# Softmax denominators inverted once per head from a compact DRAM read, with the normalising multiply moved to GpSimd in the routing phase

A Trainium2 kernel in raw Bass, reviewed for correctness before it was run.

## The reference

~~~python
import numpy as np
import jax
import jax.numpy as jnp
def _softmax(x, axis=-1):
    return jax.nn.softmax(x, axis=axis)
def _gelu(x):
    return jax.nn.gelu(x, approximate=True)
def _silu(x):
    return jax.nn.silu(x)
def _sigmoid(x):
    return jax.nn.sigmoid(x)
def _layernorm(x, axis=-1, eps=1e-05):
    m = jnp.mean(x, axis=axis, keepdims=True)
    v = jnp.var(x, axis=axis, keepdims=True)
    return (x - m) / jnp.sqrt(v + eps)
def _scatter_add(tgt, idx, src, axis=0):
    return tgt.at[idx].add(src)
def _segment_sum(src, seg, n):
    return jax.ops.segment_sum(src, seg, n)
kernel_name = 'mk_adaln_d1_jaxref_r4_48d38d'
def setup_inputs(seed: int=0):
    np.random.seed(seed)
    _w = jnp.asarray
    def _L0_attn_setup():
        import jax, jax.numpy as jnp
        import numpy as np
        B, S, D_IN = (4, 512, 256)
        EMBED, HEADS = (256, 16)
        HEAD_DIM = EMBED // HEADS
        key = jax.random.key(seed)
        k1, k2, k3 = jax.random.split(key, 3)
        x = jax.random.normal(k1, (B, S, D_IN), dtype=jnp.float32)
        lim_qkv = float(np.sqrt(6.0 / (D_IN + 3 * EMBED)))
        lim_o = float(np.sqrt(6.0 / (EMBED + EMBED)))
        w_qkv = jax.random.uniform(k2, (3 * EMBED, D_IN), minval=-lim_qkv, maxval=lim_qkv, dtype=jnp.float32)
        b_qkv = jnp.zeros((3 * EMBED,), dtype=jnp.float32)
        w_o = jax.random.uniform(k3, (EMBED, EMBED), minval=-lim_o, maxval=lim_o, dtype=jnp.float32)
        b_o = jnp.zeros((EMBED,), dtype=jnp.float32)
        return {'x': x, 'w_qkv': w_qkv, 'b_qkv': b_qkv, 'w_o': w_o, 'b_o': b_o}
    _L0_attn_in = _L0_attn_setup()
    def _L0_ffn_setup():
        import jax, jax.numpy as jnp
        import numpy as np
        H = 256
        I = 128
        E = 32
        TOP_K = 6
        N_GROUP = 8
        TOPK_GROUP = 4
        SCALE = 2.5
        N_SHARED = 2
        SI = I * N_SHARED
        B, S = (2, 256)
        key = jax.random.key(seed)
        ks = jax.random.split(key, 8)
        x = jax.random.normal(ks[0], (B, S, H), jnp.float32)
        gate_weight = jax.random.normal(ks[1], (E, H), jnp.float32) * 0.02
        e_score_correction_bias = jax.random.normal(ks[2], (E,), jnp.float32) * 0.01
        experts_gate_up = jax.random.normal(ks[3], (E, 2 * I, H), jnp.float32) * 0.02
        experts_down = jax.random.normal(ks[4], (E, H, I), jnp.float32) * 0.02
        shared_gate_w = jax.random.normal(ks[5], (SI, H), jnp.float32) * 0.02
        shared_up_w = jax.random.normal(ks[6], (SI, H), jnp.float32) * 0.02
        shared_down_w = jax.random.normal(ks[7], (H, SI), jnp.float32) * 0.02
        return {'x': x, 'gate_weight': gate_weight, 'e_score_correction_bias': e_score_correction_bias, 'experts_gate_up': experts_gate_up, 'experts_down': experts_down, 'shared_gate_w': shared_gate_w, 'shared_up_w': shared_up_w, 'shared_down_w': shared_down_w}
    _L0_ffn_in = _L0_ffn_setup()
    _L0_c = _w((lambda *s: np.random.randn(*s).astype(np.float32) * 0.05)(4, 256))
    _L0_wmod = _w((lambda *s: np.random.randn(*s).astype(np.float32) * 0.05)(256, 6 * 256) * 256 ** (-0.5))
    _d = {'L0_attn_x': _L0_attn_in['x'], 'L0_attn_w_qkv': _L0_attn_in['w_qkv'], 'L0_attn_b_qkv': _L0_attn_in['b_qkv'], 'L0_attn_w_o': _L0_attn_in['w_o'], 'L0_attn_b_o': _L0_attn_in['b_o'], 'L0_ffn_gate_weight': _L0_ffn_in['gate_weight'], 'L0_ffn_e_score_correction_bias': _L0_ffn_in['e_score_correction_bias'], 'L0_ffn_experts_gate_up': _L0_ffn_in['experts_gate_up'], 'L0_ffn_experts_down': _L0_ffn_in['experts_down'], 'L0_ffn_shared_gate_w': _L0_ffn_in['shared_gate_w'], 'L0_ffn_shared_up_w': _L0_ffn_in['shared_up_w'], 'L0_ffn_shared_down_w': _L0_ffn_in['shared_down_w'], 'L0_c': _L0_c, 'L0_wmod': _L0_wmod}
    _x0 = _d['L0_attn_x']
    _d['L0_attn_x'] = jax.random.normal(jax.random.fold_in(jax.random.key(seed), 1), (4, 1024, 256), dtype=_x0.dtype)
    del _x0
    return _d
def reference(L0_attn_x, L0_attn_w_qkv, L0_attn_b_qkv, L0_attn_w_o, L0_attn_b_o, L0_ffn_gate_weight, L0_ffn_e_score_correction_bias, L0_ffn_experts_gate_up, L0_ffn_experts_down, L0_ffn_shared_gate_w, L0_ffn_shared_up_w, L0_ffn_shared_down_w, L0_c, L0_wmod):
    def _L0_attn_ref(x, w_qkv, b_qkv, w_o, b_o):
        import jax, jax.numpy as jnp
        import numpy as np
        B, S, D_IN = (4, 512, 256)
        EMBED, HEADS = (256, 16)
        HEAD_DIM = EMBED // HEADS
        b, s, _ = x.shape
        qkv = jnp.einsum('bsi,oi->bso', x, w_qkv) + b_qkv
        qkv = qkv.reshape(b, s, HEADS, 3 * HEAD_DIM).transpose(0, 2, 1, 3)
        q, k, v = jnp.split(qkv, 3, axis=-1)
        scale = 1.0 / jnp.sqrt(jnp.float32(HEAD_DIM))
        attn = jnp.einsum('bhqd,bhkd->bhqk', q, k) * scale
        attn = jax.nn.softmax(attn, axis=-1)
        vals = jnp.einsum('bhqk,bhkd->bhqd', attn, v)
        vals = vals.reshape(b, s, EMBED)
        out = jnp.einsum('bse,oe->bso', vals, w_o) + b_o
        return out
    def _L0_ffn_ref(x, gate_weight, e_score_correction_bias, experts_gate_up, experts_down, shared_gate_w, shared_up_w, shared_down_w):
        import jax, jax.numpy as jnp
        import numpy as np
        H = 256
        I = 128
        E = 32
        TOP_K = 6
        N_GROUP = 8
        TOPK_GROUP = 4
        SCALE = 2.5
        N_SHARED = 2
        SI = I * N_SHARED
        B, S = (2, 256)
        b, s, h = x.shape
        xf = x.reshape(-1, h)
        T = xf.shape[0]
        logits = xf.astype(jnp.float32) @ gate_weight.astype(jnp.float32).T
        scores = jax.nn.sigmoid(logits)
        sfc = scores + e_score_correction_bias[None, :]
        gs = E // N_GROUP
        group_scores = sfc.reshape(T, N_GROUP, gs).max(axis=-1)
        _, gidx = jax.lax.top_k(group_scores, TOPK_GROUP)
        gmask = jnp.zeros((T, N_GROUP), bool).at[jnp.arange(T)[:, None], gidx].set(True)
        smask = jnp.repeat(gmask, gs, axis=1)
        masked = jnp.where(smask, sfc, 0.0)
        _, topk_idx = jax.lax.top_k(masked, TOP_K)
        tw = jnp.take_along_axis(scores, topk_idx, axis=1)
        tw = tw / (tw.sum(-1, keepdims=True) + 1e-20)
        tw = (tw * SCALE).astype(xf.dtype)
        combine = jnp.zeros((T, E), xf.dtype).at[jnp.arange(T)[:, None], topk_idx].add(tw)
        def expert_step(acc, inp):
            gu, dn, c = inp
            g = xf @ gu[:I].T
            u = xf @ gu[I:].T
            o = jax.nn.silu(g) * u @ dn.T
            return (acc + c[:, None] * o, None)
        routed, _ = jax.lax.scan(expert_step, jnp.zeros_like(xf), (experts_gate_up, experts_down, combine.T))
        sh = jax.nn.silu(xf @ shared_gate_w.T) * (xf @ shared_up_w.T)
        shared_out = sh @ shared_down_w.T
        return (routed + shared_out).reshape(b, s, h)
    x = L0_attn_x
    mod = (_silu(L0_c) @ L0_wmod).reshape(L0_c.shape[0], 6, 1, -1)
    sa, ca, ga, sb, cb, gb = (mod[:, 0], mod[:, 1], mod[:, 2], mod[:, 3], mod[:, 4], mod[:, 5])
    ga = (2 * (ga >= 0) - 1) * jnp.maximum(jnp.abs(ga), 0.25)
    gb = (2 * (gb >= 0) - 1) * jnp.maximum(jnp.abs(gb), 0.25)
    h = _layernorm(x, axis=-1) * (1 + ca) + sa
    x = x + ga * _L0_attn_ref(h, L0_attn_w_qkv, L0_attn_b_qkv, L0_attn_w_o, L0_attn_b_o)
    h = _layernorm(x, axis=-1) * (1 + cb) + sb
    x = x + gb * _L0_ffn_ref(h, L0_ffn_gate_weight, L0_ffn_e_score_correction_bias, L0_ffn_experts_gate_up, L0_ffn_experts_down, L0_ffn_shared_gate_w, L0_ffn_shared_up_w, L0_ffn_shared_down_w)
    return x
_drawn_inputs = setup_inputs
def setup_inputs(seed=0):
    import zlib
    import numpy as np
    out = dict(_drawn_inputs(seed))
    spreads = {'L0_attn_b_qkv': (0.0, 0.312), 'L0_attn_b_o': (0.0, 0.314)}
    factors = {'L0_attn_w_qkv': 4.29,
     'L0_ffn_gate_weight': 8.0,
     'L0_ffn_e_score_correction_bias': 8.0,
     'L0_ffn_experts_gate_up': 8.0,
     'L0_ffn_experts_down': 8.0,
     'L0_ffn_shared_gate_w': 8.0,
     'L0_ffn_shared_up_w': 8.0,
     'L0_ffn_shared_down_w': 8.0}
    for name, (base, spread) in spreads.items():
        noise = np.random.default_rng([zlib.crc32(name.encode()), seed]).standard_normal(out[name].shape)
        drawn = base * np.exp(spread * noise) if base else spread * noise
        out[name] = jnp.asarray(drawn.astype(out[name].dtype))
    for name, factor in factors.items():
        out[name] = (out[name] * factor).astype(out[name].dtype)
    return out
~~~

## The kernel before

This version passed the check below.

Parts that the change does not touch are left out, as marked.

~~~python
from contextlib import ExitStack
import concourse.bass as bass
from concourse import mybir
from concourse.alu_op_type import AluOpType as ALU
ACT = mybir.ActivationFunctionType
F32 = mybir.dt.float32
BF16 = mybir.dt.bfloat16
I32 = mybir.dt.int32
AX = mybir.AxisListType
P = 128
B, S, D = 4, 1024, 256
H, HD = 16, 16
T = B * S
KC = D // P
CH = 512
TPC = CH // P
CPB = S // CH
LN_EPS = 1e-5
HG = 4
NG = H // HG
KT = S // P
QROWS = 6 * HD
Q_PART = (0, 0, 0, 1, 1, 2)
K_PART = (0, 1, 2, 0, 1, 0)
HI, MID, LO = range(3)
E, TOPK = 32, 6
GROUPS, TOPG = 8, 4
EPG = E // GROUPS
INTER = 128
SHARED = 256
ROUTED_SCALE = 2.5
WORD = 4
EBITS = 5
TILES = (T * TOPK - E) // P + E
CAP = T + P
LIST_ROWS = E * CAP + E * P
ROW = D + E
RES_ROWS = T * TOPK + 2 * E * P
SA, CA, GA, SB_, CB, GB = range(6)
# ... lines 40 to 44 left out
class Chain:
# ... lines 46 to 52 left out
    def loop(self, first, end, links, body):
# ... lines 54 to 58 left out
        self.count = start + (end - first) * links
def mean_and_variance(nc, chain, mean, var, diff, stats, varied):
    even, odd = stats[:, :, 1], stats[:, :, 4]
    nc.vector.tensor_tensor(mean, even, odd, ALU.add)
# ... lines 63 to 67 left out
    nc.vector.scalar_tensor_tensor(out=var, in0=diff, scalar=0.25, in1=var, op0=ALU.mult,
                                   op1=ALU.add).then_inc(varied, 1)
def inverse_deviation(nc, chain, out, scratch, std, var):
    chain.link(nc.vector.reciprocal(out, std))
    chain.link(nc.vector.tensor_tensor(scratch, out, out, ALU.mult))
# ... lines 73 to 75 left out
def setup_phase(nc, env):
    with ExitStack() as ctx:
        def sb(name, shape, dt):
            return ctx.enter_context(nc.sbuf_tensor(name, shape, dt))
# ... lines 80 to 85 left out
        psC = ctx.enter_context(nc.psum_tensor("psC", [P, 4, KC, B], F32))
        psB = ctx.enter_context(nc.psum_tensor("psB", [P, 4, 512], F32))
# ... lines 88 to 93 left out
        def _(sp):
# ... lines 95 to 97 left out
            sp.dma_start(env.bqk[:], env.bqk_d).then_inc(loads, 16)
            sp.dma_start(env.bv_bc[:], env.bv_d.to_broadcast([P, D])).then_inc(loads, 16)
            sp.wait_ge(loads, 16 * n_loads)
        @block.gpsimd
        def _(pool):
            nc.gpsimd.memset(env.ident[:], 0.0).then_inc(zero, 1)
            pool.wait_ge(zero, 1)
            nc.gpsimd.affine_select(out=env.ident[:], in_=env.ident[:], compare_op=ALU.not_equal, fill=1.0, base=0,
                                    pattern=[[-1, P]], channel_multiplier=1).then_inc(zero, 1)
            pool.wait_ge(zero, 2)
        @block.scalar
        def _(act):
# ... lines 110 to 137 left out
        def _(pe):
            pe.wait_ge(silu, 1)
            for n, kind in enumerate((SA, CA, SB_, CB)):
                for m in range(KC):
                    for k in range(KC):
                        last = nc.tensor.matmul(psC[:, n, m], wmod_sb[:, k, kind * D + m * P:kind * D + m * P + P],
                                                scT[:, k], start=(k == 0), stop=(k == KC - 1))
            last.then_inc(chan, 1)
            pe.wait_ge(rep, 1)
            for n in range(2 * B):
# ... lines 148 to 155 left out
def projection_phase(nc, env):
    NCH = B * CPB
    QKT = 2 * KC
    with ExitStack() as ctx:
        def sb(name, shape, dt):
            return ctx.enter_context(nc.sbuf_tensor(name, shape, dt))
# ... lines 162 to 175 left out
        psT = ctx.enter_context(nc.psum_tensor("psT", [P, KC, CH], F32))
        psQK = ctx.enter_context(nc.psum_tensor("psQK", [P, QKT, CH], F32))
        psV = ctx.enter_context(nc.psum_tensor("psV", [P, 2, 2, D], F32))
# ... lines 179 to 192 left out
        def _(sp):
# ... lines 194 to 196 left out
            def store(c, b, u):
# ... lines 198 to 202 left out
                for g in range(NG):
                    sp.dma_start(env.v_d[bass.ds(b, 1), g, :, u * TPC:(u + 1) * TPC].rearrange("o p k n -> (o p) k n"),
                                 vst[:, u, :, g * HG:(g + 1) * HG, :].rearrange("p i h n -> p i (h n)")
                                 ).then_inc(v_stored[u], 16)
            def body(b, last):
                for u in range(CPB):
                    c = b * CPB + u
# ... lines 210 to 220 left out
        def _(dve):
            LN_LINKS = 8
            def norm(c, b, u):
# ... lines 224 to 232 left out
                for i in range(TPC):
                    ins = nc.vector.tensor_scalar(xhat[:, u, i], xin[:, u, i], mean[:, u, i:i + 1], rstd[:, u, i:i + 1],
                                                  ALU.subtract, ALU.mult)
                ins.then_inc(normed, 1)
            def split(c, j):
                dve.wait_ge(p0_ok, QKT * c + j + 1)
                nc.vector.tensor_tensor(rest[:, j], full[:, j], parts[:, j, HI], ALU.subtract).then_inc(r_ok, 1)
            def split_last(c, j):
                dve.wait_ge(p1_ok, QKT * c + j + 1)
                nc.vector.tensor_tensor(parts[:, j, LO], rest[:, j], parts[:, j, MID], ALU.subtract).then_inc(p2_ok, 1)
            def values(c, b, u):
                for n in range(2):
                    dve.wait_ge(v_done, 2 * c + n + 1)
                    if n == 0:
                        wait(dve, v_stored[u], 16 * NG * b)
                    nc.vector.tensor_tensor(
                        vst[:, u, 2 * n:2 * n + 2, :, 0:HD], psV[:, n].rearrange("p i (h d) -> p i h d", h=H),
                        env.bv_bc[:].rearrange("p (h d) -> p h d", h=H).unsqueeze(1).to_broadcast([P, 2, H, HD]),
                        ALU.add).then_inc(v_ok, 1)
            def body(b, last):
                for u in range(CPB):
                    c = b * CPB + u
# ... lines 255 to 261 left out
                    values(c, b, u)
            nc.vector.memset(vst[:, :, :, :, HD:2 * HD], 1.0).then_inc(ones_ok, 1)
            dve.wait_ge(ones_ok, 1)
            norm(0, 0, 0)
            over_batches(dve, body)
        @block.scalar
        def _(act):
# ... lines 269 to 284 left out
            def second(c, j):
                act.wait_ge(r_ok, QKT * c + j + 1)
                nc.scalar.activation(parts[:, j, MID], rest[:, j], ACT.Copy).then_inc(p1_ok, 1)
            def body(b, last):
                for u in range(CPB):
                    c = b * CPB + u
# ... lines 291 to 303 left out
        def _(pe):
# ... lines 305 to 312 left out
            def queries_keys(c, u):
                pe.wait_ge(modulated, KC * (c + 1))
                for j in range(QKT):
# ... lines 316 to 319 left out
                    mm.then_inc(qk_done, 1)
            def values(c, u):
                for n in range(2):
                    wait(pe, v_ok, 2 * (c - 1) + n + 1)
# ... lines 324 to 327 left out
                    mm.then_inc(v_done, 1)
            def body(b, last):
                for u in range(CPB):
                    c = b * CPB + u
# ... lines 332 to 337 left out
def attention_phase(nc, env):
    QH = S // 512
    STEPS = QH * KT
    UNITS = HG * (S // P) * 2
    UNIT_STEPS = 14
    RING = 3
    LOADS = 13
    NGR = B * NG
    with ExitStack() as ctx:
        def sb(name, shape, dt):
            return ctx.enter_context(nc.sbuf_tensor(name, shape, dt))
        qa = [sb(f"q_rows{g}", [QROWS + 1, HG, S], BF16) for g in range(NG)]
        ka = [sb(f"k_rows{g}", [QROWS + 1, HG, S], BF16) for g in range(NG)]
        va = [sb(f"v_cols{g}", [P, KT, HG * 2 * HD], F32) for g in range(NG)]
        probs = sb("probs", [P, 2, HG, 512], F32)
        o_sb = sb("o_sb", [P, HD, S // HD], F32)
        inv_sb = sb("inv_sb", [P, HD, S // HD], F32)
        piece_max = sb("piece_max", [P, 2, HG * KT], F32)
        row_max = sb("row_max", [P, HG * KT], F32)
        neg_max = sb("neg_max", [P, HG * KT], BF16)
        neg_max_t = sb("neg_max_t", [P, HG * KT], BF16)
        psE = ctx.enter_context(nc.psum_tensor("psE", [P, 2, 2, 512], F32))
        psM = ctx.enter_context(nc.psum_tensor("psM", [P, RING, 512], F32))
        psO = ctx.enter_context(nc.psum_tensor("psO", [P, 512], F32))
        (ones_ok, scored, exp_ok, summed, piece_done, piece_read, max_ready, max_stored, max_there, o_read, inverted, ch) = (
            env.sem("att_" + n) for n in ("ones_ok", "scored", "exp_ok", "summed", "piece_done", "piece_read",
                                          "max_ready", "max_stored", "max_there", "o_read", "inverted", "chain"))
        loaded = [env.sem(f"att_loaded{g}") for g in range(NG)]
        o_stored, inv_stored = env.sem("att_o_stored"), env.sem("att_inv_stored")
        def over_batches(eng, body):
            body(0, False)
            with eng.Fori(1, B - 1) as b:
                body(b, False)
            body(B - 1, True)
        def units_of(s):
            return range(*(min(UNITS, -(-UNITS * n // UNIT_STEPS)) for n in (s, s + 1)))
        block = ctx.enter_context(nc.Block())
        @block.sync
        def _(sp):
            def load(b, g):
                for r in range(6):
                    for n, (rows, part) in enumerate(((qa, Q_PART[r]), (ka, K_PART[r]))):
                        sp.dma_start(
                            rows[g][HD * r:HD * (r + 1)],
                            env.qk_parts[n, part, bass.ds(b, 1), g // 2, (g % 2) * HG * HD:(g % 2 + 1) * HG * HD, :]
                            .rearrange("o (h d) t -> (o d) h t", d=HD)).then_inc(loaded[g], 16)
                sp.dma_start(va[g][:], env.v_d[bass.ds(b, 1), g].rearrange("o p k n -> (o p) k n")
                             ).then_inc(loaded[g], 16)
            def put_max(group, g):
                sp.wait_ge(max_ready, group + 1)
                for n in range(P // 32):
                    sp.dma_start(env.max_d[:, n], neg_max_t[32 * n:32 * n + 32, :]).then_inc(max_stored, 16)
                sp.wait_ge(max_stored, 4 * 16 * (group + 1))
                sp.dma_start(qa[g][QROWS:QROWS + 1].rearrange("o h t -> o (h t)"),
                             env.max_d.rearrange("h n r -> (h n r)").unsqueeze(0)).then_inc(max_there, 16)
            def store(b, g):
                sp.wait_ge(o_read, QH * (b * NG + g + 1))
                sp.dma_start(env.o_d[bass.ds(b, 1), g].rearrange("o p r a -> (o p) r a"), o_sb[:]
                             ).then_inc(o_stored, 16)
                sp.wait_ge(inverted, QH * (b * NG + g + 1))
                sp.dma_start(env.inv_d[bass.ds(b, 1), g].rearrange("o p r a -> (o p) r a"), inv_sb[:]
                             ).then_inc(inv_stored, 16)
            def body(b, last):
                for g in range(NG):
                    if not (last and g == NG - 1):
                        put_max(b * NG + g + 1, (g + 1) % NG)
                    if not last:
                        sp.wait_ge(summed, STEPS * (b * NG + g + 1))
                        load(b + 1, g)
                    store(b, g)
            for g in range(NG):
                load(0, g)
            put_max(0, 0)
            over_batches(sp, body)
            sp.wait_ge(o_stored, 16 * NGR)
            sp.wait_ge(inv_stored, 16 * NGR)
        @block.vector
        def _(dve):
            LINKS = 2
            def piece_maximum(group, n):
                dve.wait_ge(piece_done, UNITS * group + n + 1)
                return nc.vector.tensor_reduce(piece_max[:, n % 2, n // 2:n // 2 + 1], psM[:, n % RING], AX.X,
                                               ALU.max).then_inc(piece_read, 1)
            def finish(group):
                chain = Chain(dve, ch, LINKS * group)
                dve.wait_ge(piece_read, UNITS * (group + 1))
                chain.link(nc.vector.tensor_tensor(row_max[:], piece_max[:, 0], piece_max[:, 1], ALU.max))
                chain.link(nc.vector.tensor_scalar(neg_max[:], row_max[:], -1.0, None, ALU.mult))
                wait(dve, max_stored, 4 * 16 * group)
                nc.vector.transpose(neg_max_t[:], neg_max[:]).then_inc(max_ready, 1)
            def invert(group, qh):
                dve.wait_ge(o_read, QH * group + qh + 1)
                if qh == 0:
                    wait(dve, inv_stored, 16 * group)
                half = slice(qh * 32, (qh + 1) * 32)
                nc.vector.reciprocal(inv_sb[:, :, half], o_sb[:, :, half]).then_inc(inverted, 1)
            def body(b, last):
                for g in range(NG):
                    group = b * NG + g
                    more = not (last and g == NG - 1)
                    for n in range(UNITS):
                        if more:
                            piece_maximum(group + 1, n)
                        if n == UNITS // 4 and not (isinstance(group, int) and group == 0):
                            invert(group - 1, 1)
                        if n == UNITS * 3 // 4:
                            invert(group, 0)
                    if more:
                        finish(group + 1)
            for g in range(NG):
                nc.vector.memset(ka[g][QROWS:QROWS + 1], 1.0).then_inc(ones_ok, 1)
            for n in range(UNITS):
                piece_maximum(0, n)
            finish(0)
            over_batches(dve, body)
            invert(NGR - 1, 1)
        @block.scalar
        def _(act):
            def copy_out(b, g, qh):
                act.wait_ge(summed, STEPS * (b * NG + g) + KT * (qh + 1))
                if qh == 0:
                    wait(act, o_stored, 16 * (b * NG + g))
                wait(act, inverted, QH * (b * NG + g - 1) + qh + 1)
                nc.scalar.activation(o_sb[:, :, qh * 32:(qh + 1) * 32], psO[:].rearrange("p (a r) -> p r a", r=HD),
                                     ACT.Copy).then_inc(o_read, 1)
            def body(b, last):
                for g in range(NG):
                    for s in range(STEPS):
                        step = STEPS * (b * NG + g) + s
                        for pair in range(2):
                            act.wait_ge(scored, 2 * step + pair + 1)
                            if pair == 0:
                                wait(act, summed, step - 1)
                            nc.scalar.activation(
                                probs[:, s % 2, 2 * pair:2 * pair + 2], psE[:, pair], ACT.Exp,
                                scale=HD ** -0.5).then_inc(exp_ok, 1)
                        if s == KT:
                            copy_out(b, g, 0)
# ... lines 476 to 480 left out
        def _(pe):
            def piece(group, g, n):
                qt, h, kh = (n // 2) % KT, n // (2 * KT), n % 2
                used = n - RING if n >= RING else (-1, -3, -2)[n]
                wait(pe, piece_read, UNITS * group + used + 1)
                nc.tensor.matmul(psM[:, n % RING], qa[g][0:QROWS, h, qt * P:(qt + 1) * P],
                                 ka[g][0:QROWS, h, kh * 512:(kh + 1) * 512], start=True, stop=True
                                 ).then_inc(piece_done, 1)
            def scores(step, g, s, pair):
                wait(pe, exp_ok, 2 * (step - 1) + pair + 1)
                qh, kt = s // KT, s % KT
                for i in range(2):
                    h = 2 * pair + i
                    mm = nc.tensor.matmul(psE[:, pair, i], ka[g][:, h, kt * P:(kt + 1) * P],
                                          qa[g][:, h, qh * 512:(qh + 1) * 512], start=True, stop=True)
                mm.then_inc(scored, 1)
            def weighted_values(group, g, s):
                qh, kt = s // KT, s % KT
                pe.wait_ge(exp_ok, 2 * (STEPS * group + s) + 2)
                if kt == 0:
                    wait(pe, o_read, QH * group + qh)
                for h in range(HG):
                    mm = nc.tensor.matmul(psO[32 * h:32 * h + 32], va[g][:, kt, 32 * h:32 * h + 32],
                                          probs[:, s % 2, h], start=(kt == 0), stop=(kt == KT - 1))
                mm.then_inc(summed, 1)
            def body(b, last):
                for g in range(NG):
                    group = b * NG + g
                    ahead = not (last and g == NG - 1)
                    pe.wait_ge(max_there, 16 * (group + 1))
                    if ahead:
                        pe.wait_ge(loaded[(g + 1) % NG], 16 * LOADS * (b + 1 + (g + 1) // NG))
                    for s in range(STEPS):
                        step = STEPS * group + s
# ... lines 515 to 523 left out
                        elif not (isinstance(b, int) and b == 0 and g == 0):
                            weighted_values(group - 1, (g - 1) % NG, STEPS - 1)
            pe.wait_ge(ones_ok, NG)
            pe.wait_ge(loaded[0], 16 * LOADS)
            for n in range(UNITS):
                piece(0, 0, n)
            over_batches(pe, body)
            weighted_values(NGR - 1, NG - 1, STEPS - 1)
def route_phase(nc, env):
    NCH = B * CPB
    SC = SHARED // P
    with ExitStack() as ctx:
        def sb(name, shape, dt=F32):
            return ctx.enter_context(nc.sbuf_tensor(name, shape, dt))
        def ps(name, shape, dt=F32):
            return ctx.enter_context(nc.psum_tensor(name, shape, dt))
        wo, wsd, wo_g, wsd_g = (sb(n, [P, KC, D]) for n in ("wo", "wsd", "wo_g", "wsd_g"))
        bo_bc, bo_g = (sb(n, [P, D]) for n in ("bo_bc", "bo_g"))
        gate_w = sb("gate_w", [P, KC, E])
        ebias = sb("ebias", [P, E])
        wsg = sb("wsg", [P, KC, 2 * SHARED])
        num, rdn, vals, h2T = (sb(n, [P, 2, KC, CH]) for n in ("num", "rdn", "vals", "h2T"))
        xin, h2 = (sb(n, [P, 2, TPC, D]) for n in ("xin2", "h2"))
        xhat = sb("xhat2", [P, TPC, D])
        stats = sb("stats2", [P, TPC, 6])
        mean, diff, var, std, rstd, newton, wsum, wrec, tok6 = (sb(n, [P, TPC]) for n in (
            "mean2", "diff2", "var2", "std2", "rstd2", "newton2", "wsum", "wrec", "tok6"))
        rows = sb("rows", [P, 2, TPC, ROW])
        sc = sb("sc", [P, 2, TPC, E])
        sfc, masked, slot, dest = (sb(n, [P, TPC, E]) for n in ("sfc", "masked", "slot", "dest"))
        gmax, gmask, top, top_f = (sb(n, [P, TPC, 8]) for n in ("gmax", "gmask", "top", "top_f"))
# ... lines 555 to 579 left out
        BANK = {("g", 0): 0, ("u", 0): 1, ("g", 1): 2, ("u", 1): 0}
# ... lines 581 to 590 left out
        LOADS = 2 * HD + 1
        CONST_LOADS = 6
        CONSTS = 10 + WORD
# ... lines 594 to 600 left out
        block = ctx.enter_context(nc.Block())
        @block.sync
        def _(sp):
            for to, of in ((wo, env.woT), (gate_w, env.gateT), (wsg, env.wsgT), (wsd, env.wsdT)):
                sp.dma_start(to[:], of.rearrange("(k p) n -> p k n", p=P)).then_inc(const_in, 16)
            sp.dma_start(bo_bc[:], env.bo_d.to_broadcast([P, D])).then_inc(const_in, 16)
            sp.dma_start(ebias[:], env.ebias_d.to_broadcast([P, E])).then_inc(const_in, 16)
            def load(c, b, u):
                wait(sp, x2_ok, c - 1)
                sums = env.o_d[bass.ds(b, 1)].rearrange("o g (j n) r a -> (o g j) n r a", n=2 * HD)
                inverse = env.inv_d[bass.ds(b, 1)].rearrange("o g (j n) r a -> (o g j) n r a", n=2 * HD)
                heads = slice(u * H // CPB, (u + 1) * H // CPB)
                for r in range(HD):
                    part = slice(HD * (r % 8), HD * (r % 8 + 1))
                    for to, of in ((num, sums[heads, 0:HD, r]), (rdn, inverse[heads, HD:2 * HD, r])):
                        sp.dma_start(to[part, u, r // 8].rearrange("d (h a) -> d h a", h=H // CPB),
                                     of.rearrange("h d a -> d h a")).then_inc(ins[u], 16)
                sp.dma_start(xin[:, u], x_d[bass.ds(c, 1)].rearrange("o p i d -> (o p) i d")).then_inc(ins[u], 16)
            def body(b, last):
                for u in range(CPB):
                    load(b * CPB + u, b, u)
            over_batches(sp, body)
            sp.dma_start(env.down_w[:], env.downT.rearrange("e p n -> p e n")).then_inc(down_in, 16)
            sp.wait_ge(consts, CONSTS)
            spare = env.lists[E * CAP:LIST_ROWS].rearrange("(k p) n -> p k n", p=P)
            for k in range(E):
# ... lines 627 to 635 left out
        def _(pool):
# ... lines 637 to 643 left out
            g.iota(tile_no[:], [[P, 2], [1, WORD]], base=1 - WORD, channel_multiplier=1, **floats).then_inc(consts, 1)
            for k in range(WORD):
                g.memset(shift_w[:, k:k + 1], float(1 << (EBITS * k))).then_inc(consts, 1)
            g.memset(pad_row[:, 0:D], 0.0).then_inc(consts, 1)
            g.iota(pad_row[:, D:ROW].bitcast(I32), [[P, E]], base=T * TOPK, channel_multiplier=1).then_inc(consts, 1)
            g.iota(spare_to[:], [[P, E], [0, E]], base=T * TOPK + E * P, channel_multiplier=1).then_inc(consts, 1)
            pool.wait_ge(consts, CONSTS - 1)
            g.affine_select(out=before[:], in_=ones[:], compare_op=ALU.is_gt, fill=0.0, base=0, pattern=[[1, P]],
                            channel_multiplier=-1).then_inc(consts, 1)
            def body(b, last):
                for u in range(CPB):
                    c = b * CPB + u
                    pool.wait_ge(rows_ok, c + 1)
                    pool.wait_ge(routed, c + 1)
                    wait(pool, marked, c)
                    g.tensor_tensor(mark[:], pad_row[:, 0:1], pad_row[:, 0:1], ALU.add).then_inc(marked, 1)
                    for i in range(TPC):
                        for j in range(TOPK):
                            g.indirect_dma_start(
                                env.lists[:, :], bass.IndirectOffsetOnAxis(ap=slot6[:, u, i, j:j + 1], axis=0),
                                rows[:, u, i, :], None).then_inc(scattered[u], 16)
            over_batches(pool, body)
            pool.wait_ge(pads_ok, 1)
            for e in range(E):
                g.indirect_dma_start(env.lists[:, :], bass.IndirectOffsetOnAxis(ap=pad_slot[:, e:e + 1], axis=0),
                                     pad_row[:, :], None).then_inc(pads_out, 16)
            for u in range(CPB):
                pool.wait_ge(scattered[u], 16 * B * TPC * TOPK)
            pool.wait_ge(pads_out, 16 * E)
        @block.scalar
        def _(act):
            a = nc.scalar
            def front(c, b, u):
# ... lines 677 to 681 left out
                for k in range(KC):
                    act.wait_ge(turned, KC * c + k + 1)
                    if k == 0:
                        wait(act, gu_done, 2 * SC * (c - 1))
                    a.activation(h2T[:, u, k], psT[:, k], ACT.Copy).then_inc(h2T_ok, 1)
                act.wait_ge(gated, c + 1)
                wait(act, routed, c - 1)
                a.activation(sc[:, u].rearrange("p i e -> p (i e)"), logits, ACT.Sigmoid).then_inc(sc_ok, 1)
            def gate_shared(c):
                for m in range(SC):
                    act.wait_ge(gu_done, 2 * (SC * c + m) + 1)
                    wait(act, a_ok, SC * (c - 1) + m + 1)
                    a.activation(silu[:, m], psGU[:, BANK["g", m]], ACT.Silu).then_inc(silu_ok, 1)
            def body(b, last):
                for u in range(CPB):
                    front(b * CPB + u, b, u)
                    gate_shared(b * CPB + u)
            over_batches(act, body)
        @block.vector
        def _(dve):
            v = nc.vector
            chain = Chain(dve, ch)
            link = chain.link
            def bc(ap, *shape):
                return ap.to_broadcast([P, *shape])
            def scale_out(b):
                ga = env.modb[:, bass.ds(b, 1), 0, :]
                v.tensor_tensor(wo_g[:], wo[:], bc(ga, KC, D), ALU.mult)
                v.tensor_tensor(bo_g[:].unsqueeze(1), bo_bc[:].unsqueeze(1), ga, ALU.mult).then_inc(wo_ok, 1)
                dve.wait_ge(wo_ok, b + 1)
            def scale_shared(b):
                v.tensor_tensor(wsd_g[:], wsd[:], bc(env.modb[:, bass.ds(b, 1), 3, :], KC, D),
                                ALU.mult).then_inc(wsd_ok, 1)
            def values(c, b, u):
                dve.wait_ge(ins[u], 16 * LOADS * (b + 1))
                wait(dve, projected, c - 1)
                v.tensor_tensor(vals[:, u], num[:, u], rdn[:, u], ALU.mult).then_inc(vals_ok, 1)
            def front(c, b, u):
                def tile(i):
                    return env.x2[:, bass.ds(TPC * c + i, 1)].rearrange("p o d -> p (o d)")
                link(v.tensor_tensor(xin[:, u], xin[:, u], bc(bo_g[:].unsqueeze(1), TPC, D), ALU.add))
                dve.wait_ge(projected, c + 1)
                v.tensor_tensor(env.x2[:, bass.ds(TPC * c, TPC)], psX[:], xin[:, u], ALU.add).then_inc(x2_ok, 1)
                dve.wait_ge(x2_ok, c + 1)
                v.tensor_copy(mean[:, 0:1], bo_bc[:, 0:1])
                for i in range(TPC):
# ... lines 728 to 741 left out
                dve.wait_ge(h2_ok, c + 1)
            def best(of):
                v.tensor_copy(top_f[:, :, 0:1], of[:, :, 0:1])
                for i in range(TPC):
# ... lines 746 to 751 left out
                link(v.tensor_copy(top_f[:], top_at[:]))
            def pick(of, out):
                link(v.tensor_tensor(picked[:], hot[:], bc(of.unsqueeze(2), TPC, TOPK, E), ALU.mult))
                with nc.allow_low_precision(reason="whole numbers below 2 ** 24, or float32"):
# ... lines 756 to 804 left out
            def add_shared(c):
                dve.wait_ge(y_done, c + 1)
                x2 = env.x2[:, bass.ds(TPC * c, TPC)]
                v.tensor_tensor(x2, psX[:], x2, ALU.add).then_inc(y_read, 1)
            v.memset(ones_e[:], 1.0).then_inc(zeroed, 1)
            v.memset(count[:, 0], 0.0).then_inc(zeroed, 1)
            dve.wait_ge(zeroed, 2)
            dve.wait_ge(const_in, 16 * CONST_LOADS)
            dve.wait_ge(consts, CONSTS)
            values(0, 0, 0)
            def body(b, last):
                for u in range(CPB):
                    c = b * CPB + u
                    if u == 0:
                        scale_out(b)
                    front(c, b, u)
                    if not (last and u == CPB - 1):
                        values(c + 1, b + u, (u + 1) % 2)
                    if not none_before(c):
                        add_shared(c - 1)
                        route(c - 1, b - 1 + u, (u + 1) % 2)
                    if u == 0:
                        scale_shared(b)
                    multiply_shared(c)
            body(0, False)
            chain.loop(1, B - 1, 78, lambda b: body(b, False))
            body(B - 1, True)
# ... lines 832 to 853 left out
        def _(pe):
            t_ = nc.tensor
            def project(c, b, u):
                pe.wait_ge(vals_ok, c + 1)
                pe.wait_ge(wo_ok, b + 1)
                wait(pe, y_read, c - 1)
                for i in range(TPC):
                    for m in range(KC):
                        mm = t_.matmul(psX[:, i], vals[:, u, m, i * P:(i + 1) * P], wo_g[:, m], start=(m == 0),
                                       stop=(m == KC - 1))
                mm.then_inc(projected, 1)
            def turn(c, u):
                pe.wait_ge(h2_ok, c + 1)
# ... lines 867 to 903 left out
            def place(c):
# ... lines 905 to 908 left out
                t_.matmul(psP[:, TPC * E:2 * TPC * E], ones[:], flat, start=True, stop=True).then_inc(placed, 1)
            def body(b, last):
                for u in range(CPB):
                    c = b * CPB + u
# ... lines 913 to 923 left out
def expert_phase(nc, env):
    DEEP = 8
    STEPS = TILES + 3
    with ExitStack() as ctx:
        def sb(name, shape, dt=F32):
            return ctx.enter_context(nc.sbuf_tensor(name, shape, dt))
# ... lines 930 to 937 left out
        psX, psGU, psA, psY = (ctx.enter_context(nc.psum_tensor(n, [P, 2, 512], F32)) for n in (
# ... lines 939 to 944 left out
        GROUP = 4
        WEIGHT_LOADS = E // GROUP
# ... lines 947 to 971 left out
        def _(sp):
            sp.dma_start(place[:], env.table_d.unsqueeze(0)).then_inc(place_in, 16)
            for e in range(0, E, GROUP):
                sp.dma_start(gu_w[:, e:e + GROUP], env.guT[e:e + GROUP].rearrange("e (k p) n -> p e k n", p=P)
# ... lines 976 to 985 left out
        def _(pe):
# ... lines 987 to 1016 left out
            def wait_rows(eng, t, u):
                eng.wait_ge(rows_in[u], 16 * (t // DEEP + 1) if isinstance(t, int) else (t - u) * (16 // DEEP) + 16)
            pe.wait_ge(place_in, 16)
            pe.wait_ge(weights_in, 16 * WEIGHT_LOADS)
# ... lines 1021 to 1035 left out
        def _(dve):
            expert = experts(dve)
            def body(t, u):
# ... lines 1039 to 1054 left out
                if exists(t - 3):
                    dve.wait_ge(y_done, t - 2)
                    nc.vector.tensor_copy(y[:, (u - 3) % DEEP], psY[:, (u + 1) % 2, 0:D]).then_inc(y_ok, 1)
            def wait_round(eng, sem, t, u):
                wait(eng, sem, 16 * (t // DEEP) if isinstance(t, int) else (t - u) * (16 // DEEP))
            dve.wait_ge(place_in, 16)
            over_steps(dve, body)
        @block.gpsimd
        def _(pool):
            def body(t, u):
                if exists(t - 3):
                    n = (u - 3) % DEEP
                    pool.wait_ge(dest_ok, t - 2)
                    pool.wait_ge(y_ok, t - 2)
                    pool.wait_ge(marked, t - 2)
                    nc.gpsimd.tensor_tensor(mark[:, 0:1], mark[:, 1:2], mark[:, 1:2], ALU.add).then_inc(marked, 1)
                    nc.gpsimd.indirect_dma_start(
                        env.results[:, :], bass.IndirectOffsetOnAxis(ap=dest[:, n:n + 1], axis=0), y[:, n], None
                        ).then_inc(scattered[n], 16)
            nc.gpsimd.memset(mark[:], 0.0).then_inc(marked, 1)
            pool.wait_ge(marked, 1)
            over_steps(pool, body)
            for u in range(DEEP):
                pool.wait_ge(scattered[u], 16 * ((TILES - u + DEEP - 1) // DEEP))
def combine_phase(nc, env):
    TILES_B = S // P
    BUFS = 4
    with ExitStack() as ctx:
        def sb(name, shape, dt=F32):
            return ctx.enter_context(nc.sbuf_tensor(name, shape, dt))
# ... lines 1085 to 1092 left out
        def _(sp):
            def load(t, u):
                wait(sp, summed, t - BUFS + 1)
                sp.dma_start(six[:, u], results[bass.ds(t, 1)].rearrange("o p j d -> (o p) j d")
                             ).then_inc(six_in[u], 16)
# ... lines 1098 to 1103 left out
        def _(act):
            def store(t, u):
                act.wait_ge(summed, t + 1)
                act.dma_start(out[bass.ds(t, 1)].rearrange("o p d -> (o p) d"), acc[:, u, 0]).then_inc(stored[u], 16)
            with act.Fori(0, T // P // BUFS) as i:
# ... lines 1109 to 1113 left out
        def _(dve):
            chain = Chain(dve, ch)
            def tile(i, u, t, b):
# ... lines 1117 to 1132 left out
                nc.vector.tensor_tensor(acc[:, u, 0], acc[:, u, 1], env.x2[:, bass.ds(t, 1)].rearrange(
                    "p o d -> p (o d)"), ALU.add).then_inc(summed, 1)
            def batch(b):
                for n in range(TILES_B):
# ... lines 1137 to 1140 left out
def declare(nc, env, ctx):
    def sb(name, shape, dt):
        return ctx.enter_context(nc.sbuf_tensor(name, shape, dt))
    def dram(name, shape, dt):
        return nc.dram_tensor(name, shape, dt).ap()
    env.sem = lambda name: ctx.enter_context(nc.semaphore(name))
    env.ident = sb("ident", [P, P], F32)
    env.modc = sb("modc", [P, 4, KC, B], F32)
    env.modb = sb("modb", [P, B, 4, D], F32)
    env.qk_parts = dram("qk_parts", (2, 3, B, KC, P, S), BF16)
    env.v_d = dram("v_values", (B, NG, P, KT, HG * 2 * HD), F32)
    env.max_d = dram("maxima", (HG * KT, P // 32, 32), BF16)
    env.o_d = dram("o_sums", (B, NG, P, HD, S // HD), F32)
    env.inv_d = dram("inverse_sums", (B, NG, P, HD, S // HD), F32)
    env.lists = dram("lists", (LIST_ROWS, ROW), F32)
    env.table_d = dram("tile_table", (2 * P, 2), I32)
    env.results = dram("results", (RES_ROWS, D), F32)
def declare_projection(nc, env, ctx):
    env.wqkv = ctx.enter_context(nc.sbuf_tensor("wqkv", [P, 3, KC, D], F32))
    env.bqk = ctx.enter_context(nc.sbuf_tensor("bqk", [P, 2, KC], F32))
    env.bv_bc = ctx.enter_context(nc.sbuf_tensor("bv_bc", [P, D], F32))
def declare_experts(nc, env, ctx):
    env.x2 = ctx.enter_context(nc.sbuf_tensor("x2", [P, T // P, D], F32))
    env.weights = ctx.enter_context(nc.sbuf_tensor("weights", [P, T // P, TOPK], F32))
    env.down_w = ctx.enter_context(nc.sbuf_tensor("down_w", [P, E, D], F32))
# ... lines 1166 to 1176 left out
def layout(given):
    import numpy as np
    D_ = given["L0_attn_x"].shape[-1]
# ... lines 1180 to 1198 left out
def kernel(**inputs):
# ... lines 1200 to 1204 left out
    aps = {name: nc.dram_tensor(f"in_{name}_dram", a.shape, mybir.dt.from_np(a.dtype), kind="ExternalInput").ap()
# ... lines 1206 to 1211 left out
    env.out = nc.dram_tensor("out_0_dram", (T, D), F32, kind="ExternalOutput").ap()
# ... lines 1213 to 1217 left out
~~~

## The change

The attention phase used to invert the whole output tile, although only one row of denominators per head is needed. Now the sums are stored first, the 64x64 denominators of a group are read back from `o_d` into `den`, inverted once and stored in a 32-fold smaller `inv_d`. The routing phase broadcasts those inverses over the 16 head dimensions while loading them. It also hands the multiply of sums by inverses to GpSimd, running two chunks ahead, so that the Vector engine is relieved of it.

~~~diff
--- before.py
+++ after.py
@@ -350,21 +350,23 @@
         ka = [sb(f"k_rows{g}", [QROWS + 1, HG, S], BF16) for g in range(NG)]
         va = [sb(f"v_cols{g}", [P, KT, HG * 2 * HD], F32) for g in range(NG)]
         probs = sb("probs", [P, 2, HG, 512], F32)
         o_sb = sb("o_sb", [P, HD, S // HD], F32)
-        inv_sb = sb("inv_sb", [P, HD, S // HD], F32)
+        den = sb("den", [HG * HD, S // HD], F32)
+        inverse = sb("inverse", [HG * HD, S // HD], F32)
         piece_max = sb("piece_max", [P, 2, HG * KT], F32)
         row_max = sb("row_max", [P, HG * KT], F32)
         neg_max = sb("neg_max", [P, HG * KT], BF16)
         neg_max_t = sb("neg_max_t", [P, HG * KT], BF16)
         psE = ctx.enter_context(nc.psum_tensor("psE", [P, 2, 2, 512], F32))
         psM = ctx.enter_context(nc.psum_tensor("psM", [P, RING, 512], F32))
         psO = ctx.enter_context(nc.psum_tensor("psO", [P, 512], F32))
-        (ones_ok, scored, exp_ok, summed, piece_done, piece_read, max_ready, max_stored, max_there, o_read, inverted, ch) = (
+        (ones_ok, scored, exp_ok, summed, piece_done, piece_read, max_ready, max_stored, max_there, o_read,
+         o_stored, den_in, inverted, inv_stored, ch) = (
             env.sem("att_" + n) for n in ("ones_ok", "scored", "exp_ok", "summed", "piece_done", "piece_read",
-                                          "max_ready", "max_stored", "max_there", "o_read", "inverted", "chain"))
+                                          "max_ready", "max_stored", "max_there", "o_read", "o_stored", "den_in", "inverted", "inv_stored",
+                                          "chain"))
         loaded = [env.sem(f"att_loaded{g}") for g in range(NG)]
-        o_stored, inv_stored = env.sem("att_o_stored"), env.sem("att_inv_stored")
         def over_batches(eng, body):
             body(0, False)
             with eng.Fori(1, B - 1) as b:
                 body(b, False)
@@ -393,24 +395,36 @@
             def store(b, g):
                 sp.wait_ge(o_read, QH * (b * NG + g + 1))
                 sp.dma_start(env.o_d[bass.ds(b, 1), g].rearrange("o p r a -> (o p) r a"), o_sb[:]
                              ).then_inc(o_stored, 16)
-                sp.wait_ge(inverted, QH * (b * NG + g + 1))
-                sp.dma_start(env.inv_d[bass.ds(b, 1), g].rearrange("o p r a -> (o p) r a"), inv_sb[:]
+            def load_sums(b, g):
+                sp.wait_ge(o_stored, 16 * (b * NG + g + 1))
+                sp.dma_start(den[:], env.o_d[bass.ds(b, 1), g].rearrange("o (j n) r a -> (o j) n r a", n=2 * HD)[:, HD]
+                             ).then_inc(den_in, 16)
+            def store_inverse(b, g):
+                sp.wait_ge(inverted, b * NG + g + 1)
+                sp.dma_start(env.inv_d[bass.ds(b, 1), g].rearrange("o j r a -> (o j r) a"), inverse[:]
                              ).then_inc(inv_stored, 16)
             def body(b, last):
                 for g in range(NG):
+                    first = isinstance(b, int) and b == 0 and g == 0
+                    before = (b, g - 1) if g else (b - 1, NG - 1)
+                    if not first:
+                        load_sums(*before)
                     if not (last and g == NG - 1):
                         put_max(b * NG + g + 1, (g + 1) % NG)
+                    if not first:
+                        store_inverse(*before)
                     if not last:
                         sp.wait_ge(summed, STEPS * (b * NG + g + 1))
                         load(b + 1, g)
                     store(b, g)
             for g in range(NG):
                 load(0, g)
             put_max(0, 0)
             over_batches(sp, body)
-            sp.wait_ge(o_stored, 16 * NGR)
+            load_sums(B - 1, NG - 1)
+            store_inverse(B - 1, NG - 1)
             sp.wait_ge(inv_stored, 16 * NGR)
         @block.vector
         def _(dve):
             LINKS = 2
@@ -424,41 +438,36 @@
                 chain.link(nc.vector.tensor_tensor(row_max[:], piece_max[:, 0], piece_max[:, 1], ALU.max))
                 chain.link(nc.vector.tensor_scalar(neg_max[:], row_max[:], -1.0, None, ALU.mult))
                 wait(dve, max_stored, 4 * 16 * group)
                 nc.vector.transpose(neg_max_t[:], neg_max[:]).then_inc(max_ready, 1)
-            def invert(group, qh):
-                dve.wait_ge(o_read, QH * group + qh + 1)
-                if qh == 0:
-                    wait(dve, inv_stored, 16 * group)
-                half = slice(qh * 32, (qh + 1) * 32)
-                nc.vector.reciprocal(inv_sb[:, :, half], o_sb[:, :, half]).then_inc(inverted, 1)
+            def invert(group):
+                dve.wait_ge(den_in, 16 * (group + 1))
+                wait(dve, inv_stored, 16 * group)
+                nc.vector.reciprocal(inverse[:], den[:]).then_inc(inverted, 1)
             def body(b, last):
                 for g in range(NG):
                     group = b * NG + g
                     more = not (last and g == NG - 1)
                     for n in range(UNITS):
                         if more:
                             piece_maximum(group + 1, n)
-                        if n == UNITS // 4 and not (isinstance(group, int) and group == 0):
-                            invert(group - 1, 1)
-                        if n == UNITS * 3 // 4:
-                            invert(group, 0)
+                        if n == UNITS // 2 and not (isinstance(group, int) and group == 0):
+                            invert(group - 1)
                     if more:
                         finish(group + 1)
             for g in range(NG):
                 nc.vector.memset(ka[g][QROWS:QROWS + 1], 1.0).then_inc(ones_ok, 1)
             for n in range(UNITS):
                 piece_maximum(0, n)
             finish(0)
             over_batches(dve, body)
-            invert(NGR - 1, 1)
+            invert(NGR - 1)
         @block.scalar
         def _(act):
             def copy_out(b, g, qh):
                 act.wait_ge(summed, STEPS * (b * NG + g) + KT * (qh + 1))
                 if qh == 0:
                     wait(act, o_stored, 16 * (b * NG + g))
-                wait(act, inverted, QH * (b * NG + g - 1) + qh + 1)
                 nc.scalar.activation(o_sb[:, :, qh * 32:(qh + 1) * 32], psO[:].rearrange("p (a r) -> p r a", r=HD),
                                      ACT.Copy).then_inc(o_read, 1)
             def body(b, last):
                 for g in range(NG):
@@ -541,9 +550,9 @@
         bo_bc, bo_g = (sb(n, [P, D]) for n in ("bo_bc", "bo_g"))
         gate_w = sb("gate_w", [P, KC, E])
         ebias = sb("ebias", [P, E])
         wsg = sb("wsg", [P, KC, 2 * SHARED])
-        num, rdn, vals, h2T = (sb(n, [P, 2, KC, CH]) for n in ("num", "rdn", "vals", "h2T"))
+        num, inv, vals, h2T = (sb(n, [P, 2, KC, CH]) for n in ("num", "inv", "vals", "h2T"))
         xin, h2 = (sb(n, [P, 2, TPC, D]) for n in ("xin2", "h2"))
         xhat = sb("xhat2", [P, TPC, D])
         stats = sb("stats2", [P, TPC, 6])
         mean, diff, var, std, rstd, newton, wsum, wrec, tok6 = (sb(n, [P, TPC]) for n in (
@@ -606,16 +615,19 @@
             sp.dma_start(bo_bc[:], env.bo_d.to_broadcast([P, D])).then_inc(const_in, 16)
             sp.dma_start(ebias[:], env.ebias_d.to_broadcast([P, E])).then_inc(const_in, 16)
             def load(c, b, u):
                 wait(sp, x2_ok, c - 1)
+                wait(sp, vals_ok, c - 1)
                 sums = env.o_d[bass.ds(b, 1)].rearrange("o g (j n) r a -> (o g j) n r a", n=2 * HD)
-                inverse = env.inv_d[bass.ds(b, 1)].rearrange("o g (j n) r a -> (o g j) n r a", n=2 * HD)
                 heads = slice(u * H // CPB, (u + 1) * H // CPB)
+                inverse = env.inv_d[bass.ds(b, 1)].rearrange("o g j r a -> (o g j) r a")
                 for r in range(HD):
                     part = slice(HD * (r % 8), HD * (r % 8 + 1))
-                    for to, of in ((num, sums[heads, 0:HD, r]), (rdn, inverse[heads, HD:2 * HD, r])):
-                        sp.dma_start(to[part, u, r // 8].rearrange("d (h a) -> d h a", h=H // CPB),
-                                     of.rearrange("h d a -> d h a")).then_inc(ins[u], 16)
+                    sp.dma_start(num[part, u, r // 8].rearrange("d (h a) -> d h a", h=H // CPB),
+                                 sums[heads, 0:HD, r].rearrange("h d a -> d h a")).then_inc(ins[u], 16)
+                    sp.dma_start(inv[part, u, r // 8].rearrange("d (h a) -> d h a", h=H // CPB),
+                                 inverse[heads, r].unsqueeze(0).to_broadcast([HD, H // CPB, S // HD])
+                                 ).then_inc(ins[u], 16)
                 sp.dma_start(xin[:, u], x_d[bass.ds(c, 1)].rearrange("o p i d -> (o p) i d")).then_inc(ins[u], 16)
             def body(b, last):
                 for u in range(CPB):
                     load(b * CPB + u, b, u)
@@ -649,11 +661,17 @@
             g.iota(spare_to[:], [[P, E], [0, E]], base=T * TOPK + E * P, channel_multiplier=1).then_inc(consts, 1)
             pool.wait_ge(consts, CONSTS - 1)
             g.affine_select(out=before[:], in_=ones[:], compare_op=ALU.is_gt, fill=0.0, base=0, pattern=[[1, P]],
                             channel_multiplier=-1).then_inc(consts, 1)
+            def values(c, b, u):
+                pool.wait_ge(ins[u], 16 * LOADS * (b + 1))
+                wait(pool, projected, c - 1)
+                g.tensor_tensor(vals[:, u], num[:, u], inv[:, u], ALU.mult).then_inc(vals_ok, 1)
             def body(b, last):
                 for u in range(CPB):
                     c = b * CPB + u
+                    if not last:
+                        values(c + 2, b + 1, u)
                     pool.wait_ge(rows_ok, c + 1)
                     pool.wait_ge(routed, c + 1)
                     wait(pool, marked, c)
                     g.tensor_tensor(mark[:], pad_row[:, 0:1], pad_row[:, 0:1], ALU.add).then_inc(marked, 1)
@@ -661,8 +679,10 @@
                         for j in range(TOPK):
                             g.indirect_dma_start(
                                 env.lists[:, :], bass.IndirectOffsetOnAxis(ap=slot6[:, u, i, j:j + 1], axis=0),
                                 rows[:, u, i, :], None).then_inc(scattered[u], 16)
+            for u in range(CPB):
+                values(u, 0, u)
             over_batches(pool, body)
             pool.wait_ge(pads_ok, 1)
             for e in range(E):
                 g.indirect_dma_start(env.lists[:, :], bass.IndirectOffsetOnAxis(ap=pad_slot[:, e:e + 1], axis=0),
@@ -704,19 +724,16 @@
             link = chain.link
             def bc(ap, *shape):
                 return ap.to_broadcast([P, *shape])
             def scale_out(b):
+                wait(dve, projected, CPB * b)
                 ga = env.modb[:, bass.ds(b, 1), 0, :]
                 v.tensor_tensor(wo_g[:], wo[:], bc(ga, KC, D), ALU.mult)
                 v.tensor_tensor(bo_g[:].unsqueeze(1), bo_bc[:].unsqueeze(1), ga, ALU.mult).then_inc(wo_ok, 1)
                 dve.wait_ge(wo_ok, b + 1)
             def scale_shared(b):
                 v.tensor_tensor(wsd_g[:], wsd[:], bc(env.modb[:, bass.ds(b, 1), 3, :], KC, D),
                                 ALU.mult).then_inc(wsd_ok, 1)
-            def values(c, b, u):
-                dve.wait_ge(ins[u], 16 * LOADS * (b + 1))
-                wait(dve, projected, c - 1)
-                v.tensor_tensor(vals[:, u], num[:, u], rdn[:, u], ALU.mult).then_inc(vals_ok, 1)
             def front(c, b, u):
                 def tile(i):
                     return env.x2[:, bass.ds(TPC * c + i, 1)].rearrange("p o d -> p (o d)")
                 link(v.tensor_tensor(xin[:, u], xin[:, u], bc(bo_g[:].unsqueeze(1), TPC, D), ALU.add))
@@ -810,17 +827,14 @@
             v.memset(count[:, 0], 0.0).then_inc(zeroed, 1)
             dve.wait_ge(zeroed, 2)
             dve.wait_ge(const_in, 16 * CONST_LOADS)
             dve.wait_ge(consts, CONSTS)
-            values(0, 0, 0)
             def body(b, last):
                 for u in range(CPB):
                     c = b * CPB + u
                     if u == 0:
                         scale_out(b)
                     front(c, b, u)
-                    if not (last and u == CPB - 1):
-                        values(c + 1, b + u, (u + 1) % 2)
                     if not none_before(c):
                         add_shared(c - 1)
                         route(c - 1, b - 1 + u, (u + 1) % 2)
                     if u == 0:
@@ -1150,9 +1164,9 @@
     env.qk_parts = dram("qk_parts", (2, 3, B, KC, P, S), BF16)
     env.v_d = dram("v_values", (B, NG, P, KT, HG * 2 * HD), F32)
     env.max_d = dram("maxima", (HG * KT, P // 32, 32), BF16)
     env.o_d = dram("o_sums", (B, NG, P, HD, S // HD), F32)
-    env.inv_d = dram("inverse_sums", (B, NG, P, HD, S // HD), F32)
+    env.inv_d = dram("inverse_sums", (B, NG, HG, HD, S // HD), F32)
     env.lists = dram("lists", (LIST_ROWS, ROW), F32)
     env.table_d = dram("tile_table", (2 * P, 2), I32)
     env.results = dram("results", (RES_ROWS, D), F32)
 def declare_projection(nc, env, ctx):
~~~

## The check

The check is the build for the chip, then a run in the instruction-level simulator with its race detector on. The run must end, and the outputs must be finite and agree with the reference within bounds. The ways it can end:

A. it passes
B. a data race: two accesses to the same memory (SBUF, PSUM or DRAM) that nothing orders, a PSUM bank conflict among them
C. a semaphore race: a wait that different increments can meet, or an increment or clear that is not ordered with a wait and can change what the wait sees
D. deadlock or hang: instructions wait on each other for ever, whether the build finds the cycle, the simulator stops, or the run times out
E. NaN or inf turns up in an output or on the way
F. wrong values: finite, but they differ from the reference by more than the check allows
G. a read of memory that was never written or still holds another tile's data, or an access out of bounds
H. the build refuses the kernel: no space, an operand or instruction that the hardware rules do not allow, or a check of the builder such as low-precision accumulation
I. the chip stops the program with an error

## The review, before the run

**Least trusted: `xin` in `route_phase`.** SP writes `xin[:, u]` with the 33rd DMA of `load`, counted on `ins[u]`. The Vector engine reads and rewrites it in the first instruction of `front`: `link(v.tensor_tensor(xin[:, u], xin[:, u], bc(bo_g[:].unsqueeze(1), TPC, D), ALU.add))`.

Before the change, the Vector engine's own `values` held `dve.wait_ge(ins[u], 16 * LOADS * (b + 1))`. It ran as `values(0, 0, 0)` before the first body and as `values(c + 1, ...)` after each `front(c)`. That wait therefore also covered `xin` for the next `front`.

Now `values` lives on GpSimd, and only `pool` waits on `ins[u]`. For c = 0 the Vector engine passes these waits:
- `zeroed` 2.
- `const_in` 96, which covers the six constant loads only.
- `consts`, which comes from the constant setup.
- `wo_ok` 1, its own increment. `wait(dve, projected, 0)` asks for nothing.

Then it touches `xin[:, 0]`. The wait that would imply `ins[0]` through `vals_ok` and the PE is `dve.wait_ge(projected, c + 1)`, and it stands one line after the add. `link` orders only the Vector engine with itself.

The other chunks have the same gap. Before `front(c)` the engine has seen `projected` at c, which implies `values(c - 1)` and not the load of chunk c.

Timing does not hide it. The `xin` DMA queues behind 32 transfers of 256-byte runs, about 1 MiB in all. The Vector engine needs only two short multiplies after the constants land. The Trainium skill's "DMA: Bandwidth & Descriptors" says that only the full completion count shows that data has landed. A read here meets an unfinished write, and the DMA may also overwrite the sum.

**DMA shape in `load_sums`.** The source `[:, HD]` is (4, 16, 64) and `den[:]` is (64, 64). The element order agrees: partition j*16 + r. The two outer source dimensions cannot merge, since j steps 32768 and r steps 64. Other visible transfers match shapes exactly, so a builder check could refuse this one.

**Attention semaphores.**
- `o_stored`, `den_in` and `inv_stored` each have one DMA in flight. `load_sums` waits for the store, and `store_inverse` waits for `inverted`.
- `den` is rewritten only after SP passed `inverted` for the previous group. `inverse` is rewritten only after `inv_stored` 16*group.
- `o_sb` now has no Vector reader. The remaining `wait(act, o_stored, ...)` guards its reuse.
- Deadlock: SP issues `load_sums(group-1)` before `put_max(group+1)`. The Vector engine's `invert(group-1)` at n = 32 needs that load and the `inv_stored` of the inverse store before it, which SP issued earlier, and `finish(group+1)` follows. The store needs `o_read` from the weighted sum issued by the PE at step 0, behind five pieces whose waits on the ring of three need only reads that the Vector engine makes before `invert(group-1)`. No cycle.
- Totals: 15 inversions in the bodies plus `invert(NGR - 1)` make 16. The final wait is 16*NGR.

**Route semaphores.**
- GpSimd runs `values` 2 + 2*3 = 8 times, which equals NCH. `values(c + 2)` needs `x2_ok` and `vals_ok` at c + 1 (the SP load) and `projected` at c + 1. All come before `routed` for c. No cycle.
- `LOADS` is still 33. `ins[u]` is not advanced for c + 2 until `vals_ok` c + 1, so GpSimd's wait is unambiguous.
- `num` and `inv` reuse is guarded by `wait(sp, vals_ok, c - 1)`, and `vals` reuse by `projected` at c - 1. `wo_g` is guarded by the new wait in `scale_out`.
- The `chain.loop` count of 78 holds, since the removed `values` had no link.

**Layout and numerics.** `inverse[heads, r]` is (8, 64), broadcast to [16, 8, 64], and matches the `num` layout. The removed rows were copies of one denominator, so values are unchanged. SBUF use falls, and GpSimd touches SBUF only.

Chances: A 4%, B 77%, C 1%, D 1%, E 4%, F 1%, G 3%, H 9%, I 0%.

Forecast: B.

## The result

The version read memory that it had not written, or went out of bounds.

~~~text
RuntimeError: Attempt to read data for sbuf tensor xin2 (id: 68) accessed memory that's uninitialized
~~~

## The repair

A later version passed the same check. Against the failing version:

~~~diff
--- before.py
+++ after.py
@@ -730,18 +730,19 @@
                 v.tensor_tensor(wo_g[:], wo[:], bc(ga, KC, D), ALU.mult)
                 v.tensor_tensor(bo_g[:].unsqueeze(1), bo_bc[:].unsqueeze(1), ga, ALU.mult).then_inc(wo_ok, 1)
                 dve.wait_ge(wo_ok, b + 1)
             def scale_shared(b):
                 v.tensor_tensor(wsd_g[:], wsd[:], bc(env.modb[:, bass.ds(b, 1), 3, :], KC, D),
                                 ALU.mult).then_inc(wsd_ok, 1)
             def front(c, b, u):
                 def tile(i):
                     return env.x2[:, bass.ds(TPC * c + i, 1)].rearrange("p o d -> p (o d)")
+                dve.wait_ge(ins[u], 16 * LOADS * (b + 1))
                 link(v.tensor_tensor(xin[:, u], xin[:, u], bc(bo_g[:].unsqueeze(1), TPC, D), ALU.add))
                 dve.wait_ge(projected, c + 1)
                 v.tensor_tensor(env.x2[:, bass.ds(TPC * c, TPC)], psX[:], xin[:, u], ALU.add).then_inc(x2_ok, 1)
                 dve.wait_ge(x2_ok, c + 1)
                 v.tensor_copy(mean[:, 0:1], bo_bc[:, 0:1])
                 for i in range(TPC):
                     ins_ = v.bn_stats(stats[:, i], tile(i))
                 link(ins_)
                 mean_and_variance(nc, chain, mean[:], var[:], diff[:], stats[:], varied)
~~~

## Why

**The fault.** In `route_phase` SP fills `xin[:, u]` with the last of the 33 DMAs in `load` (`LOADS = 2 * HD + 1`). Each adds 16 to `ins[u]`, so a chunk is complete at 528 more. The Vector engine uses the tile in the first instruction of `front`: `link(v.tensor_tensor(xin[:, u], xin[:, u], bc(bo_g[:].unsqueeze(1), TPC, D), ALU.add))`.

Before the change, the Vector engine's own `values` held `dve.wait_ge(ins[u], 16 * LOADS * (b + 1))`. It was needed for `num` and `rdn`, but it covered `xin` as well, because all 33 transfers share the semaphore. `values(c)` always ran on that engine before `front(c)`. The change moved `values` to GpSimd and the wait went with it.

**Order of events for c = 0.** In the lines shown, the Vector engine waits for `zeroed` 2, `const_in` 96, `consts`, and its own `wo_ok` 1. None of these counts a transfer of `load`. It then reads `xin[:, 0]`.

Meanwhile SP must issue six constant loads and then 32 transfers of `num` and `inv`, about 1 MiB, before the one for `xin`. The wait that would imply the load through GpSimd and the PE, `dve.wait_ge(projected, c + 1)`, stands one line after the add.

The buffer is new to this phase, and in the lines shown its only earlier writer is that DMA. A read that comes before the DMA has landed therefore meets bytes never written for this tensor. The tool names this tensor: `xin2` is the name given to `xin`.

**The repair.** Its single added line puts `dve.wait_ge(ins[u], 16 * LOADS * (b + 1))` before the add. For b = 0 it asks for 528, all transfers of the chunk, so the `xin` transfer has landed.

The count cannot be met by a later chunk. The load of chunk c + 2 into the same `u` waits for `x2_ok` c + 1, which the Vector engine raises only later in `front(c)`. No new cycle arises, since the load of chunk c waits only for `x2_ok` and `vals_ok` to reach c - 1.

This cures the fault: it restores the missing order for every chunk and does not merely fill the buffer to quiet the check. GpSimd keeps its own wait on the same semaphore for `num` and `inv`. The new attention path, the broadcast of the inverses and the GpSimd multiply stay as they were, and the repaired version passed with them, so none of them needed mending; what failed was the wait lost when the multiply moved.

**What is not settled.** The message names the tensor, not the instruction or the trip. The code makes the first add, c = 0, the likely place. Chunk 1 had the same gap, with `xin[:, 1]` also new. From c = 2 on, an early read would have met the bytes left by chunk c - 2, which is a race and not an unwritten read. Whether the race detector would have reported anything, had the run gone on, is not run.

## On a chip

Very likely yes: in the lines shown nothing holds the Vector engine back until the load has landed, so it can add the bias to whatever bytes lie in SBUF, and the late DMA can also overwrite the sum, giving wrong outputs. This rests on the code and on the Trainium skill's "DMA: Bandwidth & Descriptors", which says that data is known to have landed only at the full completion count; no chip run is shown.

## The review in hindsight

The review named the cause, the tensor and the missing wait exactly, but chose B and gave G 3%. What decided the cause was its list of the Vector engine's waits for c = 0, none of which covers `ins[0]`.

The step that stopped short is "A read here meets an unfinished write, and the DMA may also overwrite the sum." It assumed that a missing order shows first as a race report. It did not ask what the bytes hold at that moment.

The review had the answer in hand. It placed the `xin` DMA behind 32 others and the Vector engine only two short multiplies after the constants. It looked at c = 0, the first use of a buffer allocated in this phase and, in the lines shown, written first by that DMA. If such a read comes first, it finds unwritten memory, which the simulator refuses. Only from c = 2 on would it find an earlier chunk's data there.

The 9% kept for the shapes in `load_sums` was not needed: the build took them, and the repaired version passed with them unchanged. The checks of the attention semaphores, the GpSimd counts and the layouts held.

## What to carry to other kernels

When an instruction moves to another engine, list everything its waits covered on the old engine. A semaphore shared by several loads may have been the only order for a buffer that the moved instruction never names, so check that every remaining reader still has, before its first access, a wait that covers the load. When a read is found to run ahead of its load, ask what the bytes hold on the first trip: in a fresh buffer the simulator can stop on an uninitialized read before any race is reported.
